# A change to a kernel

A Trainium2 kernel in raw Bass. Each change is traced through the code before it is run; then its result is given, and at the end why.

## The inputs

From the reference program:

~~~python
kernel_name = 'mk_prb_d1_jaxref_r8_18aa20'
~~~

The reference program's inputs, by name, type and shape:

~~~text
L0_attn_x: float32 [2, 1024, 256]
L0_attn_wq_down: float32 [256, 192]
L0_attn_wq_nope: float32 [192, 2048]
L0_attn_wq_rope: float32 [192, 1024]
L0_attn_wkv_down: float32 [256, 64]
L0_attn_wv_up: float32 [64, 3072]
L0_attn_wk_nope: float32 [64, 2048]
L0_attn_wk_rope: float32 [64, 1024]
L0_attn_wo: float32 [3072, 256]
L0_ffn_gate_w: float32 [32, 256]
L0_ffn_w_gate_proj: float32 [32, 96, 256]
L0_ffn_w_up_proj: float32 [32, 96, 256]
L0_ffn_w_down_proj: float32 [32, 256, 96]
~~~

## The kernel

This version passes the check below. Parts that the changes do not touch are left out, as marked.

~~~python
import numpy as np
import concourse.bass as bass
import concourse.mybir as mybir
from contextlib import ExitStack
F32 = mybir.dt.float32
F32R = mybir.dt.float32r
BF16 = mybir.dt.bfloat16
ALU = mybir.AluOpType
ACT = mybir.ActivationFunctionType
AXX = mybir.AxisListType.X
B, T, C = 2, 1024, 256
N = B * T
H, DN, DR = 16, 128, 64
D = DN + DR
QR, KVR = 192, 64
E, I, TOPK = 32, 96, 8
P = 128
NT = N // P
CH = 512
NCH = N // CH
TPC = CH // P
PAIRS = H // 2
# ... lines 23 to 27 left out
def ge(engine, semaphore, value):
    if not isinstance(value, int) or value > 0:
        engine.wait_ge(semaphore, value)
def tensors(nc, ctx, specs):
    return [ctx.enter_context(nc.sbuf_tensor(name, shape, dt)) for name, shape, dt in specs]
# ... lines 33 to 40 left out
def prepare(nc, d, keep):
    ctx = ExitStack()
    with ctx:
        ident = keep["ident"]
        x, xn, wl, wkg, stats, mv, var, std, rinv, tmp = tensors(nc, ctx, [
# ... lines 46 to 49 left out
        xT, = tensors(nc, ctx, [("xT", [P, 2, N], F32)])
        ps_t = [[ctx.enter_context(nc.psum_tensor(f"ps_t{h}{k}", [P, CH], F32)) for k in range(2)] for h in range(2)]
        ps_l = [ctx.enter_context(nc.psum_tensor(f"ps_l{k}", [P, CH], F32)) for k in range(3)]
        ps_n = ctx.enter_context(nc.psum_tensor("ps_n", [P, CH], F32))
        sem = lambda name: ctx.enter_context(nc.semaphore(name))
        x_loaded = [sem(f"x_loaded{g}") for g in range(NCH)]
        wkg_loaded = sem("wkg_loaded")
        y_zeroed, ident_loaded, consts16_done, folded = sem("y_zeroed"), sem("ident_loaded"), sem("consts16_done"), sem("folded")
        weights_loaded, stats_done, aggregated, norm_step = sem("weights_loaded"), sem("stats_done"), sem("aggregated"), sem("norm_step")
        std_done, normed, transposed, xT_ready = sem("std_done"), sem("normed"), sem("transposed"), sem("xT_ready")
        latent_ready, natural_ready = sem("latent_ready"), sem("natural_ready")
        hi_copied, lo_done, ahead_loaded, xT_stored = sem("hi_copied"), sem("lo_done"), sem("ahead_loaded"), sem("xT_stored")
        block = ctx.enter_context(nc.Block())
        xv = d["x"].rearrange("(n p) c -> p n c", p=P)
        @block.sync
        def _(sp):
# ... lines 66 to 75 left out
            for g in range(NCH):
                sp.wait_ge(xT_ready, 2 * (g + 1))
                sp.dma_start(d["xT"][:, :, g * CH:(g + 1) * CH], xT[:, :, g * CH:(g + 1) * CH]).then_inc(xT_stored, 16)
# ... lines 79 to 81 left out
        def _(dve):
            def normalise(g):
                tiles = range(g * TPC, (g + 1) * TPC)
                q = slice(g * TPC, (g + 1) * TPC)
                dve.wait_ge(x_loaded[g], 16)
                for t in tiles:
                    nc.vector.bn_stats(stats[:, t, :], x[:, t, :]).then_inc(stats_done, 1)
                dve.wait_ge(stats_done, TPC * (g + 1))
                for t in tiles:
                    nc.vector.bn_aggr(mv[:, t, :], stats[:, t, :]).then_inc(aggregated, 1)
                dve.wait_ge(aggregated, TPC * (g + 1))
                nc.vector.tensor_scalar(var[:, q], mv[:, q, 1], EPS, None, ALU.add).then_inc(norm_step, 1)
                dve.wait_ge(std_done, g + 1)
                nc.vector.reciprocal(rinv[:, q], std[:, q]).then_inc(norm_step, 1)
                dve.wait_ge(norm_step, 6 * g + 2)
                nc.vector.tensor_tensor(tmp[:, q], rinv[:, q], rinv[:, q], ALU.mult).then_inc(norm_step, 1)
                dve.wait_ge(norm_step, 6 * g + 3)
                nc.vector.tensor_tensor(tmp[:, q], tmp[:, q], var[:, q], ALU.mult).then_inc(norm_step, 1)
                dve.wait_ge(norm_step, 6 * g + 4)
                nc.vector.tensor_scalar(tmp[:, q], tmp[:, q], -0.5, 1.5, ALU.mult, ALU.add).then_inc(norm_step, 1)
                dve.wait_ge(norm_step, 6 * g + 5)
                nc.vector.tensor_tensor(rinv[:, q], rinv[:, q], tmp[:, q], ALU.mult).then_inc(norm_step, 1)
                dve.wait_ge(norm_step, 6 * g + 6)
                for t in tiles:
                    nc.vector.tensor_scalar(xn[:, t, :], x[:, t, :], mv[:, t, 0:1], rinv[:, t:t + 1],
                                            ALU.subtract, ALU.mult).then_inc(normed, 1)
            def low_parts(g):
                s = slice(g * CH, (g + 1) * CH)
                b, c = g // 2, g % 2
                cs = slice(c * CH, (c + 1) * CH)
                for count, lo, ps, hi in (
# ... lines 113 to 118 left out
                    nc.vector.tensor_tensor(lo, ps, hi.bitcast(F32), ALU.subtract).then_inc(lo_done, 1)
            def split_first_weights():
# ... lines 121 to 126 left out
                nc.vector.tensor_tensor(keep["rlo"][:, :], raw, keep["rhi"][:, :].bitcast(F32), ALU.subtract).then_inc(keep["a_split"], 1)
                nc.vector.tensor_tensor(keep["llo"][:, :], ps_t[0][0][:, 0:256], keep["lhi"][:, :].bitcast(F32), ALU.subtract).then_inc(keep["a_split"], 1)
            for g in range(NCH):
                normalise(g)
# ... lines 131 to 139 left out
        def _(act):
# ... lines 141 to 144 left out
            def take_xT(g):
                act.wait_ge(transposed, 2 * TPC * (g + 1))
                for k in range(2):
                    nc.scalar.activation(xT[:, k, g * CH:(g + 1) * CH], ps_t[g % 2][k][:, :], ACT.Copy).then_inc(xT_ready, 1)
# ... lines 149 to 152 left out
            for g in range(NCH):
                s = slice(g * CH, (g + 1) * CH)
# ... lines 155 to 159 left out
                cs = slice(c * CH, (c + 1) * CH)
# ... lines 161 to 178 left out
        def _(pe):
            pe.wait_ge(ident_loaded, 16)
            def turn(g):
                ge(pe, xT_ready, 2 * (g - 1))
# ... lines 183 to 189 left out
            for g in range(NCH):
                s = slice(g * CH, (g + 1) * CH)
# ... lines 192 to 194 left out
                for m, lows in ((2, 3), (0, 4), (1, 5)):
                    ge(pe, lo_done, 5 * (g - 1) + lows if g else 0)
                    ge(pe, hi_copied, 7 * (g - 1) + lows if g else 0)
# ... lines 198 to 201 left out
                ge(pe, hi_copied, 7 * g)
# ... lines 203 to 213 left out
UNITS = ROUND // CH
SLOTS = 3
UP_AT, DOWN_AT, TW = C, 2 * C, 3 * C
TURN_EXPERTS = SLOTS * P // I
assert TURN_EXPERTS * I == SLOTS * P and IT % SLOTS == 0
def load_routing(sp, d, to, slot, turn, loaded):
    for expert in range(slot * P // I, (slot * P + P - 1) // I + 1):
        first, end = max(0, expert * I - slot * P), min(P, (expert + 1) * I - slot * P)
        source = d["wT"][bass.ds(turn * TURN_EXPERTS + expert, 1), :].broadcast_to([end - first, ROUND])
        sp.dma_start(to[first:end, :], source).then_inc(loaded, 16)
ROUTED = 16 * 2
STEPS = 12
PROLOGUE = ["QR0", "KR0", "QL0", "QR1", "KR1", "QL1"]
STAGE = ["QR0", "KR0", "QR1", "KR1", "Lp", "QL0", "QL1", "L0", "Yp0", "Yp1", "B", "WA", "Y0", "Y1"]
def misc_order(first=False, last=False):
    got = []
    for b in range(B):
        for name in STAGE:
            if (name in ("B", "WA") and b) or (first and b == 0 and name in ("Lp", "Yp0", "Yp1")):
                continue
            if last and (name == "WA" or (b and name in PROLOGUE)):
                continue
            got.append((b, name))
    return got
FIRST, LATER, LAST = misc_order(first=True), misc_order(), misc_order(last=True)
AFTER_FIRST = len(PROLOGUE) + len(FIRST)
BEFORE_LAST = AFTER_FIRST + len(LATER) * (PAIRS - 2)
def misc(i, b, name):
    if b is None:
        n = PROLOGUE.index(name)
        return n, n % 2
    if isinstance(i, int) and i == 0:
        n = len(PROLOGUE) + FIRST.index((b, name))
        return n, n % 2
    if isinstance(i, int) and i == PAIRS - 1:
        n = BEFORE_LAST + LAST.index((b, name))
        return n, n % 2
    pos = LATER.index((b, name))
    if isinstance(i, int):
        n = AFTER_FIRST + len(LATER) * (i - 1) + pos
        return n, n % 2
    return i * len(LATER) + (AFTER_FIRST - len(LATER) + pos), (AFTER_FIRST + pos) % 2
def misc_predecessor(i, b, name):
# ... lines 257 to 262 left out
    at = (LAST if isinstance(i, int) and i == PAIRS - 1 else LATER).index((b, name)) - 2
    if at >= 0 and isinstance(i, int) and i == PAIRS - 1:
        return (i, *LAST[at])
    return (i, *LATER[at]) if at >= 0 else (i - 1, *LATER[at])
assert len(LATER) % 2 == 0
def step_of(k):
    c, j = (0, k) if k < TPC else (1, k - TPC)
    return c, j, max(0, j * P - c * CH), j * P >= c * CH
# ... lines 271 to 278 left out
def pieces():
    got = [(e, t, 0, (t + 1) * P) for e in range(2) for t in range(TPC)]
    for t in range(TPC, 2 * TPC):
        for e in range(2):
            got += [(e, t, 0, CH), (e, t, CH, (t + 1) * P - CH)]
    return got
PIECES = pieces()
NP = len(PIECES)
PIECE_AT = dict(zip([(5, 3)] + [(k, n) for k in (6, 7, 8, 9, 10) for n in range(4)] + [(11, n) for n in range(3)],
                    range(NP)))
assert len(PIECE_AT) == NP
SIDE = {(0, 0): ["QR0"], (0, 1): ["KR0"], (1, 0): ["QR1"], (1, 1): ["KR1"], (2, 0): ["Lp"], (2, 1): ["QL0"], (3, 1): ["QL1"],
        (4, 1): ["L0"], (6, 0): ["Yp0"], (6, 1): ["Yp1"], (7, 0): ["B"], (7, 1): ["WA"], (10, 0): ["Y0"], (10, 1): ["Y1"]}
assert [x for at in sorted(SIDE) for x in SIDE[at]] == STAGE
U = 2 * STEPS
TURNS = {1: (0, 1), 4: (2, 3)}
def is_first(i):
    return isinstance(i, int) and i == 0
def is_last(i, b=None):
    return isinstance(i, int) and i == PAIRS - 1 and b in (None, B - 1)
def attend(nc, d, keep):
    ctx = ExitStack()
    with ctx:
        khi, klo, kvn = keep["khi"], keep["klo"], keep["kvn"]
        qhi, qlo = ([[ctx.enter_context(nc.sbuf_tensor(f"q{w}{b}{e}", [P, T], F32R)) for e in range(2)] for b in range(B)]
                    for w in ("hi", "lo"))
        cosv, sinv, ident, ones, raw_a, raw_b = (keep[n] for n in ("cosv", "sinv", "ident", "ones", "raw_a", "raw_b"))
        ident16, ones16, mask16, rhi, rlo, lhi, llo = (keep[n] for n in ("ident16", "ones16", "mask16", "rhi", "rlo", "lhi", "llo"))
        rest, shifted, top, total = tensors(nc, ctx, [
            ("rest", [P, NT, E], F32), ("shifted", [P, NT, E], F32), ("top", [P, NT, 8], F32), ("total", [P, NT], F32)])
# ... lines 309 to 317 stand in the diff
        yacc = keep["yacc"]
        bank = lambda name: ctx.enter_context(nc.psum_tensor(name, [P, CH], F32))
        ps_s = [bank(f"ps_s{k}") for k in range(3)]
        ps_m = [bank(f"ps_m{k}") for k in range(2)]
        ps_m5 = ps_m + ps_s
        ps_o = bank("ps_o")
        ps_x = [bank(f"ps_x{k}") for k in range(2)]
        sem = lambda name: ctx.enter_context(nc.semaphore(name))
        a_loaded, b_loaded = sem("a_loaded"), sem("b_loaded")
        route_step, route_exp = sem("route_step"), sem("route_exp")
        scores_ready, exp_done, pv_done = sem("scores_ready"), sem("exp_done"), sem("pv_done")
        misc_ready = sem("misc_ready")
        piece_ready, piece_max, halves_joined = sem("piece_ready"), sem("piece_max"), sem("halves_joined")
        shift0_done, shift1_done = sem("shift0_done"), sem("shift1_done")
        a_split, b_split = keep["a_split"], sem("b_split")
        w_transposed, w_rows, w_stored = sem("w_transposed"), sem("w_rows"), sem("w_stored")
# ... lines 334 to 339 stand in the diff
        def pairs_loop(engine, body):
            body(0)
            with engine.Fori(1, PAIRS - 1) as i:
                body(i)
            body(PAIRS - 1)
        def probs(k, e):
            c, j, off, _ = step_of(k)
            if j == 0:
                return first[:, c, e, off:]
            return ring[:, ring_of(k)[0], e, off:]
        def sums(s, c, j, e):
            return (sum_pool if e else sum_dve), s * 10 + (3 + j if c else j)
        def consumed(i, b, name):
            s = 0 if b is None else i * 2 + b
            t = 0 if b is None else s + 1
            if name in ("QR0", "KR0", "QR1", "KR1"):
                return rope_in, t * 8 + 2 * (2 * int(name[2]) + (name[0] == "K")) + 2
            if name in ("QL0", "QL1"):
                return latent_lo, t * 4 + 2 * int(name[2]) + 2
            if name == "WA":
                return a_split, (0 if b is None else i + 1) * 4 + 4
            if name == "B":
                return b_split, i * 2 + 2
            if name in ("L0", "Lp"):
                return rec_done, s * 2 + (name == "L0")
            return y_added, (s * 4 + int(name[1]) + 1 if name[1] != "p" else (s - 1) * 4 + 2 + int(name[2]) + 1)
        @block.sync
        def _(sp):
            with sp.Fori(0, PAIRS - 1) as i:
# ... lines 369 to 372 left out
            sp.wait_ge(a_loaded, 16 * (PAIRS - 1))
            sp.wait_ge(b_loaded, 16 * (PAIRS - 1))
            sp.wait_ge(rope_sum, 4 * B * PAIRS)
            sp.dma_start(keep["xtf"][:, :, :], d["xT"][:, :, 0:ROUND]).then_inc(keep["xT_loaded"], 16)
            sp.wait_ge(a_split, 4 * PAIRS)
            sp.wait_ge(rope_in, 8 * B * PAIRS)
# ... lines 379 to 391 left out
        def _(pe):
            def side(i, b, name, products):
                _, x = misc(i, b, name)
# ... lines 395 to 397 left out
                products(ps_x[x]).then_inc(misc_ready, 1)
            def fold_a(i, b, p):
                ge(pe, a_loaded, p * 16)
                side(i, b, "WA", lambda out: fold_nope(nc, raw_a, out))
            def fold_b(i, b):
                ge(pe, b_loaded, i * 16)
# ... lines 404 to 410 left out
                side(i, b, "B", products)
            def project(i, b, name, p, to_b):
                c = int(name[2])
                s = slice((2 * to_b + c) * CH, (2 * to_b + c + 1) * CH)
# ... lines 415 to 420 left out
                if name == "QR0" and b != 0:
# ... lines 422 to 427 left out
            def piece(s, n, b):
                e, t, k0, keys = PIECES[n]
                prologue = isinstance(s, int) and s == 0
                ge(pe, piece_max, n - len(ps_m5) + 1 if prologue else s * NP + n - 1)
# ... lines 432 to 442 left out
            def scores(s, b, k, e):
# ... lines 444 to 457 left out
                ge(pe, exp_done, u - 2)
                out = ps_s[(2 * k + e) % 3]
                q = slice(c * CH + off, (c + 1) * CH)
                kk = slice(j * P, (j + 1) * P)
                nc.tensor.matmul(out[:, off:], ones16[:, :], shift[:, c, e, off:], start=True, stop=False)
# ... lines 463 to 467 left out
            def values(s, b, k, alone=False):
                c, j, off, _ = step_of(k)
                last = k in (TPC - 1, STEPS - 1)
                if j == 0:
                    ge(pe, o_copied, s * 2 + c)
# ... lines 473 to 477 left out
            def turn_weights(chunks):
                pe.wait_ge(route_step, 2 * NT + 6)
                pe.wait_ge(piece_max, B * PAIRS * NP)
                for g in chunks:
                    ge(pe, w_rows, g - 1)
# ... lines 483 to 485 left out
            def row_sums(i, b, name, s, c):
                for e in range(2):
                    pe.wait_ge(*sums(s, c, 7 if c else 3, e))
                def products(out):
                    for e in range(2):
                        mm = nc.tensor.matmul(out[64 * e:64 * e + 64, :], ones[:, 0:64], first[:, c, e, :], start=True, stop=True)
                    return mm
                side(i, b, name, products)
            def project_out(i, b, name, s, c, m):
                pe.wait_ge(b_split, i * 2 + 2 if name[1] != "p" or b else i * 2)
                pe.wait_ge(olo_done, s * 2 + c + 1)
                def products(out):
                    cols = slice(m * P, (m + 1) * P)
                    nc.tensor.matmul(out[:, :], bhi[:, cols], ohi[:, :], start=True, stop=False)
                    nc.tensor.matmul(out[:, :], bhi[:, cols], olo[:, :], start=False, stop=False)
                    return nc.tensor.matmul(out[:, :], blo[:, cols], ohi[:, :], start=False, stop=True)
                side(i, b, name, products)
            def body(i):
                for b in range(B):
                    s = i * 2 + b
                    earlier = b == 1 or not is_first(i)
                    p = i + 1 if b else i
                    for k in range(STEPS):
                        def side_work(half):
                            for name in SIDE.get((k, half), ()):
                                if is_last(i) and (name == "WA" or (b and name in PROLOGUE)):
                                    continue
                                if name in ("B", "WA"):
                                    if b == 0:
                                        fold_b(i, b) if name == "B" else fold_a(i, b, i + 1)
                                elif name == "Lp":
                                    if earlier:
                                        row_sums(i, b, name, s - 1, 1)
                                elif name == "L0":
                                    row_sums(i, b, name, s, 0)
                                elif name[:2] == "Yp":
                                    if earlier:
# ... lines 523 to 537 left out
                        elif earlier:
# ... lines 539 to 549 left out
            s = 2 * PAIRS - 1
            values(s, 1, STEPS - 1, alone=True)
            n = BEFORE_LAST + len(LAST)
# ... lines 553 to 555 left out
            for e in range(2):
                mm = nc.tensor.matmul(ps_x[n % 2][64 * e:64 * e + 64, :], ones[:, 0:64], first[:, 1, e, :], start=True, stop=True)
            mm.then_inc(misc_ready, 1)
            pe.wait_ge(olo_done, 2 * s + 2)
            for m in range(2):
                out, cols = ps_x[(n + 1 + m) % 2], slice(m * P, (m + 1) * P)
                nc.tensor.matmul(out[:, :], bhi[:, cols], ohi[:, :], start=True, stop=False)
                nc.tensor.matmul(out[:, :], bhi[:, cols], olo[:, :], start=False, stop=False)
                nc.tensor.matmul(out[:, :], blo[:, cols], ohi[:, :], start=False, stop=True).then_inc(misc_ready, 1)
        @block.scalar
        def _(act):
            def exponent(s, k, e):
# ... lines 568 to 570 left out
                if j:
                    _, before = ring_of(k)
                    ge(act, pv_done, s * U + 2 * before + e + 1)
# ... lines 574 to 579 left out
                    ge(act, *sums(sb, cb, jb, e))
                nc.scalar.activation(probs(k, e), ps_s[(2 * k + e) % 3][:, off:], ACT.Exp, scale=SCALE).then_inc(exp_done, 1)
            def first_free(i, b, c):
                if c == 0:
                    if b == 1:
                        act.wait_ge(misc_ready, misc(i, 0, "L0")[0] + 1)
                    elif not is_first(i):
                        act.wait_ge(misc_ready, misc(i, 0, "QR0")[0] - 2)
                elif b == 1 or not is_first(i):
                    act.wait_ge(misc_ready, misc(i, b, "Lp")[0] + 1)
            def latent_hi(i, b, c, to_b):
                n, x = misc(i, b, f"QL{c}")
                act.wait_ge(misc_ready, n + 1)
                cs = slice(c * CH, (c + 1) * CH)
                nc.scalar.activation(qhi[to_b][1][0:64, cs], ps_x[x][0:64, :], ACT.Copy).then_inc(hi_done, 1)
                nc.scalar.activation(qhi[to_b][0][64:P, cs], ps_x[x][64:P, :], ACT.Copy).then_inc(hi_done, 1)
            def rope_hi(s, c, to_b):
                cs = slice(c * CH, (c + 1) * CH)
                for g, to in ((2 * c, qhi), (2 * c + 1, khi)):
                    act.wait_ge(rope_sum, s * 4 + g + 1)
                    nc.scalar.activation(to[to_b][0][0:64, cs], t1[0:64, g, :], ACT.Copy).then_inc(hi_done, 1)
                    nc.scalar.activation(to[to_b][1][64:P, cs], t1[64:P, g, :], ACT.Copy).then_inc(hi_done, 1)
            def shift_matrix(s, c, e):
                if c == 0:
                    act.wait_ge(piece_max, s * NP + 8)
                    ge(act, scores_ready, (s - 1) * U + 8)
                else:
                    act.wait_ge(halves_joined, s + 1)
                    ge(act, scores_ready, s * U)
                for t in range(TPC):
# ... lines 610 to 615 stand in the diff
                nc.scalar.activation(oe[:, :], ps_o[:, :], ACT.Copy).then_inc(o_copied, 1)
            def out_hi(s, c, last_y):
                act.wait_ge(on_done, s * 2 + c + 1)
                if last_y is not None:
                    act.wait_ge(misc_ready, last_y + 1)
                nc.scalar.activation(ohi[:, :], on[:, :], ACT.Copy).then_inc(ohi_done, 1)
            def body(i):
                for b in range(B):
                    s = i * 2 + b
                    earlier = b == 1 or not is_first(i)
                    for k in range(STEPS):
# ... lines 627 to 635 stand in the diff
                            shift_matrix(s, 1, k - 1)
                        if k == 3:
                            if not is_last(i, b):
                                latent_hi(i, b, 1, 1 - b)
                                rope_hi(s + 1, 0, 1 - b)
                        if k == 4:
                            copy_out(s, 0)
                            if earlier:
                                last = misc(i, 0, "Y1")[0] if b else misc(i, 0, "QR0")[0] - 1
# ... lines 645 to 647 left out
                        if k == 7:
                            out_hi(s, 0, misc(i, b, "Yp1")[0] if earlier else None)
                        if k in (8, 9) and not is_last(i, b):
                            shift_matrix(s + 1, 0, k - 8)
                        if is_last(i, b) and k - 1 in TURNS:
                            for g in TURNS[k - 1]:
                                act.wait_ge(rope_lo, 8 * B * PAIRS)
                                act.wait_ge(w_transposed, g + 1)
                                nc.scalar.activation(wst[:, g * CH:(g + 1) * CH], ps_m[g % 2][0:E, :], ACT.Copy).then_inc(w_rows, 1)
                        if is_last(i, b) and k in (6, 7):
                            act.wait_ge(keep["xT_loaded"], 16)
                            nc.scalar.activation(keep["xhi"][k - 6][:, 0:ROUND], keep["xtf"][:, k - 6, :], ACT.Copy).then_inc(keep["x_hi"], 1)
                        if is_last(i, b) and k == 8:
                            act.wait_ge(keep["w_loaded"][0], 16)
                            nc.scalar.activation(keep["whi"][0], keep["raw"][0], ACT.Copy).then_inc(keep["expert_hi"], 1)
# ... lines 663 to 668 stand in the diff
            for e in range(2):
                shift_matrix(0, 0, e)
# ... lines 671 to 676 stand in the diff
            def rope_products(i, b, name, g, s):
                n, x = misc(i, b, name)
                c = g // 2
                ge(dve, rope_lo, (s - 1) * 8 + 2 * g + 2)
                dve.wait_ge(misc_ready, n + 1)
                nc.vector.tensor_tensor(t1[:, g, :], ps_x[x][:, :], cosv[:, c * CH:(c + 1) * CH], ALU.mult).then_inc(rope_in, 1)
                nc.vector.stream_shuffle(sh[:, g, :], ps_x[x][:, :], PAIRSWAP).then_inc(rope_in, 1)
            def latent_low(i, b, c, s, to_b):
                _, x = misc(i, b, f"QL{c}")
                cs = slice(c * CH, (c + 1) * CH)
                dve.wait_ge(hi_done, s * 12 + (6 if b is None else 2) * c + 2)
                nc.vector.tensor_tensor(qlo[to_b][1][0:64, cs], ps_x[x][0:64, :], qhi[to_b][1][0:64, cs].bitcast(F32),
                                        ALU.subtract).then_inc(latent_lo, 1)
                nc.vector.tensor_tensor(qlo[to_b][0][64:P, cs], ps_x[x][64:P, :], qhi[to_b][0][64:P, cs].bitcast(F32),
                                        ALU.subtract).then_inc(latent_lo, 1)
            def split_a(i, b, p):
                n, x = misc(i, b, "WA")
                ge(dve, a_loaded, p * 16)
                nc.vector.tensor_copy(rhi[:, :], raw_a[:, 640:1024]).then_inc(a_split, 1)
                dve.wait_ge(misc_ready, n + 1)
                nc.vector.tensor_copy(lhi[:, :], ps_x[x][:, 0:256]).then_inc(a_split, 1)
                dve.wait_ge(a_split, p * 4 + 2)
                nc.vector.tensor_tensor(rlo[:, :], raw_a[:, 640:1024], rhi[:, :].bitcast(F32), ALU.subtract).then_inc(a_split, 1)
                nc.vector.tensor_tensor(llo[:, :], ps_x[x][:, 0:256], lhi[:, :].bitcast(F32), ALU.subtract).then_inc(a_split, 1)
            def split_b(i, b):
                n, x = misc(i, b, "B")
                dve.wait_ge(misc_ready, n + 1)
                nc.vector.tensor_copy(bhi[:, :], ps_x[x][:, 0:256]).then_inc(b_split, 1)
                dve.wait_ge(b_split, i * 2 + 1)
                nc.vector.tensor_tensor(blo[:, :], ps_x[x][:, 0:256], bhi[:, :].bitcast(F32), ALU.subtract).then_inc(b_split, 1)
            def join_halves(s):
                dve.wait_ge(piece_max, s * NP + NP)
                ge(dve, shift1_done, s * 8)
                nc.vector.tensor_tensor(nm1c[:, :], nm1[:, 0, :], nm1[:, 1, :], ALU.min).then_inc(halves_joined, 1)
            def maximum(s, n):
                e, t, k0, keys = PIECES[n]
                dve.wait_ge(piece_ready, s * NP + n + 1)
                if n == 0:
                    ge(dve, shift0_done, s * 8)
                if n == 8:
                    ge(dve, halves_joined, s)
                col = e * TPC + t % TPC
                to = nm0[:, col:col + 1] if t < TPC else nm1[:, int(k0 > 0), col:col + 1]
                bank = ps_m5[n % len(ps_m5)] if isinstance(s, int) and s == 0 else ps_m[n % 2]
                nc.vector.tensor_reduce(out=to, in_=bank[:, 0:keys], axis=AXX, op=ALU.max, negate=True).then_inc(piece_max, 1)
            def add_probs(s, k):
                c, j, off, _ = step_of(k)
                dve.wait_ge(exp_done, s * U + 2 * k + 1)
                if j == 1:
                    dve.wait_ge(pv_done, s * U + 2 * (k - 1) + 1)
# ... lines 727 to 740 stand in the diff
                at = slice(b * T + c * CH, b * T + (c + 1) * CH)
                nc.vector.tensor_tensor(yacc[:, m, at], yacc[:, m, at], ps_x[x][:, :], ALU.add).then_inc(y_added, 1)
            def rope(i, b, c, s):
                for g, name in ((2 * c, f"QR{c}"), (2 * c + 1, f"KR{c}")):
                    rope_products(i, b, name, g, s)
            def rotate_first():
                for g in range(2):
                    dve.wait_ge(rope_in, 2 * g + 2)
                    nc.vector.tensor_tensor(sh[:, g, :], sh[:, g, :], sinv[:, 0:CH], ALU.mult).then_inc(rope_sin, 1)
                for g in range(2):
                    dve.wait_ge(rope_sin, g + 1)
                    nc.vector.tensor_tensor(t1[:, g, :], t1[:, g, :], sh[:, g, :], ALU.add).then_inc(rope_sum, 1)
            def body(i):
                for b in range(B):
                    s = i * 2 + b
                    earlier = b == 1 or not is_first(i)
                    for k in range(STEPS):
                        if k == 0:
# ... lines 759 to 766 stand in the diff
                            add_out(*misc(i, b, "Yp1"), s - 1, 1 - b, 1, 1)
                        if k == 7 and b == 0:
                            split_b(i, b)
                        if k == 4 and b and is_first(i):
                            route_weights()
                        for slot in range(4):
                            if (k, slot) in PIECE_AT and not is_last(i, b):
                                maximum(s + 1, PIECE_AT[k, slot])
                            if slot == 2:
                                if k == 6 and earlier:
                                    add_out(*misc(i, b, "Yp0"), s - 1, 1 - b, 1, 0)
                                if k == 7 and b == 0 and not is_last(i):
                                    split_a(i, b, i + 1)
                            if k == 10 and slot in (0, 2):
# ... lines 781 to 788 stand in the diff
                if part == 0:
                    for t in range(NT):
                        nc.vector.max(top[:, t, :], logits[:, t, :]).then_inc(route_step, 1)
                elif part == 1:
                    dve.wait_ge(route_step, NT)
                    nc.vector.tensor_tensor(shifted[:, :, :], logits[:, :, :], top[:, :, 0:1].broadcast_to([P, NT, E]),
                                            ALU.subtract).then_inc(route_step, 1)
                else:
                    for t in range(NT):
                        nc.vector.match_replace(rest[:, t, :], top[:, t, :], logits[:, t, :], MASKED * 64).then_inc(route_step, 1)
            def route_weights():
# ... lines 800 to 803 left out
                nc.vector.tensor_tensor(rest[:, :, :], rest[:, :, :], shifted[:, :, :], ALU.mult).then_inc(route_step, 1)
# ... lines 805 to 807 left out
                nc.vector.reciprocal(total[:, :], total[:, :]).then_inc(route_step, 1)
                dve.wait_ge(route_step, 2 * NT + 5)
                nc.vector.tensor_tensor(w2[:, :, :], rest[:, :, :], total[:, :].rearrange("p (n o) -> p n o", o=1).broadcast_to([P, NT, E]),
                                        ALU.mult).then_inc(route_step, 1)
            rope(0, None, 0, 0)
            rotate_first()
            latent_low(0, None, 0, 0, 0)
            rope(0, None, 1, 0)
            latent_low(0, None, 1, 0, 0)
            for n in range(NP):
                maximum(0, n)
            pairs_loop(dve, body)
            s = 2 * PAIRS - 1
# ... lines 821 to 827 stand in the diff
                add_out(n + 1 + m, (n + 1 + m) % 2, s, 1, 1, m)
        @block.gpsimd
        def _(pool):
            def rope_sum_of(s, g):
                c = g // 2
                pool.wait_ge(rope_in, s * 8 + 2 * g + 2)
                nc.gpsimd.tensor_tensor(sh[:, g, :], sh[:, g, :], sinv[:, c * CH:(c + 1) * CH], ALU.mult).then_inc(rope_sin, 1)
                pool.wait_ge(rope_sin, s * 4 + g + 1)
                nc.gpsimd.tensor_tensor(t1[:, g, :], t1[:, g, :], sh[:, g, :], ALU.add).then_inc(rope_sum, 1)
            def rope_low(s, g, to_b, before):
                c = g // 2
                cs = slice(c * CH, (c + 1) * CH)
# ... lines 840 to 846 left out
                for e, rows in ((0, slice(0, 64)), (1, slice(64, P))):
                    ge(pool, rope_lo, s * 8 + 2 * g + e)
                    nc.gpsimd.tensor_tensor(lo[to_b][e][rows, cs], t1[rows, g, :], hi[to_b][e][rows, cs].bitcast(F32),
                                            ALU.subtract).then_inc(rope_lo, 1)
                pool.wait_ge(rope_lo, s * 8 + 2 * g + 2)
            def add_probs(s, k):
                c, j, off, _ = step_of(k)
                pool.wait_ge(exp_done, s * U + 2 * k + 2)
                if j == 1:
                    pool.wait_ge(pv_done, s * U + 2 * (k - 1) + 2)
# ... lines 857 to 862 stand in the diff
            def body(i):
                for b in range(B):
                    s = i * 2 + b
                    earlier = b == 1 or not is_first(i)
                    if not is_last(i, b):
                        rope_sum_of(s + 1, 0)
# ... lines 869 to 880 stand in the diff
                        else:
                            before = sums(s, 1, k - TPC, 1)
                        if is_last(i, b) and k in (8, 9):
                            pool.wait_ge(keep["x_hi"], k - 7)
                            nc.gpsimd.tensor_tensor(keep["xlo"][k - 8][:, 0:ROUND], keep["xtf"][:, k - 8, :],
                                                    keep["xhi"][k - 8][:, 0:ROUND].bitcast(F32), ALU.subtract).then_inc(keep["x_lo"], 1)
                        if k in (5, 6, 8, 9) and not is_last(i, b):
                            rope_low(s + 1, k - 5 if k < 7 else k - 6, 1 - b, before)
            for g in (2, 3):
                rope_sum_of(0, g)
# ... lines 891 to 896 stand in the diff
        yacc, w2, ident = keep["yacc"], keep["w2"], keep["ident"]
        xtf, xhi, xlo = (keep[name] for name in ("xtf", "xhi", "xlo"))
        raw, whi, wlo, routing = (list(keep[name]) for name in ("raw", "whi", "wlo", "routing"))
        for held, name, width, dt in ((raw, "raw", TW, F32), (whi, "whi", TW, F32R), (wlo, "wlo", TW, F32R),
                                      (routing, "routing", ROUND, F32)):
            for q in range(len(held), SLOTS):
                held.append(ctx.enter_context(nc.sbuf_tensor(f"{name}{q}", [P, width], dt))[:, :])
        xres, yout = tensors(nc, ctx, [
            ("xres", [P, NT, C], F32), ("yout", [P, NT, C], F32)])
        gs, hf, hh, hl = tensors(nc, ctx, [
            ("gs", [P, 2, CH], F32), ("hf", [P, 2, CH], F32), ("hh", [P, 2, CH], F32R), ("hl", [P, 2, CH], F32R)])
        bank = lambda name: ctx.enter_context(nc.psum_tensor(name, [P, CH], F32))
        ps_y = [[bank(f"ps_y{m}{c}") for c in range(UNITS)] for m in range(2)]
        ps_g, ps_u, ps_t = bank("ps_g"), bank("ps_u"), [bank(f"ps_tr{k}") for k in range(2)]
        sem = lambda name: ctx.enter_context(nc.semaphore(name))
        x_loaded, res_loaded, w_loaded = keep["xT_loaded"], sem("res_loaded"), keep["w_loaded"]
        routing_loaded = keep["routing_loaded"]
        x_hi, x_lo, expert_hi, expert_lo = (keep[n] for n in ("x_hi", "x_lo", "expert_hi", "expert_lo"))
        gate_ready, up_ready, silu_done, gated, h_done, h_hi, h_lo, down_done = (
            sem("gate_ready"), sem("up_ready"), sem("silu_done"), sem("gated"), sem("h_done"),
            sem("h_hi"), sem("h_lo"), sem("down_done"))
        y_summed, y_transposed, y_final, stored = sem("y_summed"), sem("y_transposed"), sem("y_final"), sem("stored")
        block = ctx.enter_context(nc.Block())
# ... lines 920 to 961 left out
        def _(pe):
            def down(r, i, q, c, first):
                pe.wait_ge(h_lo, i * (SLOTS * UNITS) + (r * UR + q * UNITS + c + 1))
                if first:
                    ge(pe, y_summed, (r - 1) * 4 + 2 * c + 2 if r else 0)
                for m in range(2):
                    cols = slice(DOWN_AT + m * P, DOWN_AT + (m + 1) * P)
                    nc.tensor.matmul(ps_y[m][c][:, :], whi[q][:, cols], hh[:, c, :], start=first, stop=False, skip_group_check=True)
# ... lines 970 to 972 left out
            def turn_back(r, c):
                pe.wait_ge(y_summed, r * 4 + 2 * c + 2)
                for t in range(c * TPC, (c + 1) * TPC):
                    ge(pe, y_final, r * TR + t - t % 2 - 2)
# ... lines 977 to 980 left out
            for r in range(ROUNDS):
                pe.wait_ge(x_lo, 2 * r + 2)
                def body(i):
                    for q in range(SLOTS):
                        for c in range(UNITS):
                            n = i * (SLOTS * UNITS) + (r * UR + q * UNITS + c)
                            tokens = slice((r * UNITS + c) * CH, (r * UNITS + c + 1) * CH)
                            if c == 0:
                                pe.wait_ge(expert_lo, i * SLOTS + (r * IT + q + 1))
                            ge(pe, silu_done, n)
                            for out_ps, w0, done in ((ps_g, 0, gate_ready), (ps_u, UP_AT, up_ready)):
                                if done is up_ready:
                                    ge(pe, h_done, n)
# ... lines 994 to 1015 left out
        def _(act):
# ... lines 1017 to 1020 left out
            def split_weights(turn, q, n):
                act.wait_ge(w_loaded[q], turn * 16 + 16)
                ge(act, down_done, n * UNITS - UNITS * (SLOTS - 1))
                nc.scalar.activation(whi[q], raw[q], ACT.Copy).then_inc(expert_hi, 1)
            for r in range(ROUNDS):
                def body(i):
                    for q in range(SLOTS):
                        for c in range(UNITS):
                            n = i * (SLOTS * UNITS) + (r * UR + q * UNITS + c)
                            act.wait_ge(gate_ready, n + 1)
                            ge(act, h_done, n - 1)
# ... lines 1032 to 1040 left out
        def _(dve):
            def split_x(r):
                for k in range(2):
                    dve.wait_ge(x_hi, 2 * r + k + 1)
                    at = slice(r * ROUND, (r + 1) * ROUND)
                    nc.vector.tensor_tensor(xlo[k][:, at], xtf[:, k, :], xhi[k][:, at].bitcast(F32), ALU.subtract).then_inc(x_lo, 1)
            def split_weights(q, n):
                dve.wait_ge(expert_hi, n + 1)
                nc.vector.tensor_tensor(wlo[q], raw[q], whi[q].bitcast(F32), ALU.subtract).then_inc(expert_lo, 1)
# ... lines 1050 to 1056 left out
            for r in range(ROUNDS):
                def body(i):
                    for q in range(SLOTS):
                        for c in range(UNITS):
# ... lines 1061 to 1063 left out
                            nc.vector.tensor_tensor(gs[:, c, :], gs[:, c, :], routing[q][:, c * CH:(c + 1) * CH], ALU.mult).then_inc(gated, 1)
                            dve.wait_ge(gated, n + 1)
                            dve.wait_ge(up_ready, n + 1)
                            ge(dve, h_lo, n - 1)
                            nc.vector.tensor_tensor(hf[:, c, :], gs[:, c, :], ps_u[:, :], ALU.mult).then_inc(h_done, 1)
# ... lines 1069 to 1076 left out
                for c in range(UNITS):
                    dve.wait_ge(down_done, (r + 1) * UR - (UNITS - 1 - c))
                    for m in range(2):
                        at = slice(r * ROUND + c * CH, r * ROUND + (c + 1) * CH)
# ... lines 1081 to 1084 left out
        def _(pool):
            for r in range(ROUNDS):
                def body(i):
                    for q in range(SLOTS):
                        for c in range(UNITS):
                            n = i * (SLOTS * UNITS) + (r * UR + q * UNITS + c)
                            pool.wait_ge(h_hi, n + 1)
                            ge(pool, down_done, n - 1)
                            nc.gpsimd.tensor_tensor(hl[:, c, :], hf[:, c, :], hh[:, c, :].bitcast(F32), ALU.subtract).then_inc(h_lo, 1)
                tiles_loop(pool, body)
def build(nc, d, out):
    ctx = ExitStack()
    with ctx:
        keep = {}
        for name, shape, dt in (("ident", [P, P], F32), ("w2", [P, NT, E], F32), ("yacc", [P, 2, N], F32),
# ... lines 1100 to 1102 left out
            keep[name] = ctx.enter_context(nc.sbuf_tensor(name, shape, dt))
# ... lines 1104 to 1108 left out
        for name in ("xT_loaded", "x_hi", "x_lo", "expert_hi", "expert_lo"):
            keep[name] = ctx.enter_context(nc.semaphore(name))
        keep["routing_loaded"] = [ctx.enter_context(nc.semaphore(f"routing_loaded{q}")) for q in range(SLOTS)]
        keep["w_loaded"] = [ctx.enter_context(nc.semaphore(f"w_loaded{q}")) for q in range(SLOTS)]
        with ExitStack() as inner:
# ... lines 1114 to 1118 left out
            for w in ("khi", "klo"):
                keep[w] = [[keep["keys0"][:, 2 * (w == "klo") + e, :] for e in range(2)]]
                keep[w] += [[inner.enter_context(nc.sbuf_tensor(f"{w}{b}{e}", [P, T], F32R)) for e in range(2)] for b in range(1, B)]
# ... lines 1122 to 1125 left out
def laid_out(inputs):
# ... lines 1127 to 1134 left out
    a = np.zeros((PAIRS, P, 1024), np.float32)
    b = np.zeros((PAIRS, 96, 1280), np.float32)
    for p in range(PAIRS):
# ... lines 1138 to 1167 left out
def kernel(**inputs):
# ... lines 1169 to 1178 left out
    return r.results[0]["out_0"].reshape(B, T, C)
~~~

## The check

Each version is built for the chip and then run in the instruction-level simulator with its race detector on. The run must end, and the outputs must be finite and agree with the reference within bounds. A version can fail by a data race, a semaphore race, a deadlock, NaN or inf, wrong values, a read of memory that it has not written, or a refusal by the build. The simulator fills memory that was never written with NaN and refuses most reads of bytes that still belong to an earlier tile. The race detector takes semaphore waits and drains, with what follows from them, as order. Queue order serves between TensorE's matmuls and transposes, except in the row-tile case below; on another engine it does not order a compute instruction's write after an earlier compute instruction's read, whatever the distance. It also counts as data races, when nothing orders them, two engines on one PSUM bank and 32-partition quadrant, reads included; two matmuls from different row tiles of one tiling mode into one bank and quadrant; and two Pool instructions in which different Q7 cores both read or both write the same 16 partitions, the cores being counted from each operand's start partition. A wait on an engine's compute instruction covers its earlier compute instructions. Most reads of SBUF or PSUM bytes last written under another tensor's name are refused, padding included.

## Change 1, to the kernel above

~~~diff
--- before.py
+++ after.py
@@ -309,9 +309,9 @@
         logits, w2 = keep["logits"], keep["w2"]
         bhi, blo = tensors(nc, ctx, [("bhi", [P, 256], F32R), ("blo", [P, 256], F32R)])
         sh = keep["xtf"][:, :, :].rearrange("p k (g c) -> p (k g) c", c=CH)
-        t1, first, ring, shift, oe, rec, on, ohi, olo = tensors(nc, ctx, [
+        t1, first, ring, shift, oe, rec, checked, on, ohi, olo = tensors(nc, ctx, [
             ("t1", [P, 4, CH], F32), ("first", [P, 2, 2, CH], F32), ("ring", [P, RING, 2, CH], F32),
-            ("shift", [P, 2, 2, CH], BF16), ("oe", [P, CH], F32), ("rec", [P, CH], F32), ("on", [P, CH], F32),
+            ("shift", [P, 2, 2, CH], BF16), ("oe", [P, CH], F32), ("rec", [P, CH], F32), ("checked", [P, CH], F32), ("on", [P, CH], F32),
             ("ohi", [P, CH], F32R), ("olo", [P, CH], F32R)])
         wst = t1[0:E, :, :].rearrange("p g c -> p (g c)")
         nm0, nm1, nm1c = tensors(nc, ctx, [("nm0", [P, 8], F32), ("nm1", [P, 2, 8], F32), ("nm1c", [P, 8], F32)])
@@ -334,6 +334,7 @@
         rope_in, rope_sin, rope_sum = sem("rope_in"), sem("rope_sin"), sem("rope_sum")
         hi_done, latent_lo, rope_lo = sem("hi_done"), sem("latent_lo"), sem("rope_lo")
         sum_pool, sum_dve = sem("sum_pool"), sem("sum_dve")
+        ln_done, guess_done, o_scaled = sem("ln_done"), sem("guess_done"), sem("o_scaled")
         o_copied, rec_done, on_done, ohi_done, olo_done, y_added = (sem("o_copied"), sem("rec_done"), sem("on_done"),
                                                                     sem("ohi_done"), sem("olo_done"), sem("y_added"))
         block = ctx.enter_context(nc.Block())
@@ -610,6 +611,12 @@
                     m = (nm1c if c else nm0)[:, e * TPC + t:e * TPC + t + 1]
                     nc.scalar.activation(shift[:, c, e, t * P:(t + 1) * P], ident[:, :], ACT.Copy, scale=m).then_inc(
                         shift1_done if c else shift0_done, 1)
+            def guess_reciprocal(n, x, s, c):
+                act.wait_ge(misc_ready, n + 1)
+                ge(act, on_done, s * 2 + c)
+                nc.scalar.activation(rec[:, :], ps_x[x][:, :], ACT.Ln).then_inc(ln_done, 1)
+                act.wait_ge(ln_done, s * 2 + c + 1)
+                nc.scalar.activation(rec[:, :], rec[:, :], ACT.Exp, scale=-1.0).then_inc(guess_done, 1)
             def copy_out(s, c):
                 act.wait_ge(pv_done, s * U + (U if c else 8))
                 ge(act, on_done, s * 2 + c)
@@ -627,9 +634,13 @@
                         if k in (0, TPC):
                             first_free(i, b, k // TPC)
                         exponent(s, k, 0)
+                        if k == 5:
+                            guess_reciprocal(*misc(i, b, "L0"), s, 0)
                         if k == 3 and not is_last(i, b):
                             latent_hi(i, b, 0, 1 - b)
                         exponent(s, k, 1)
+                        if k == 2 and earlier:
+                            guess_reciprocal(*misc(i, b, "Lp"), s - 1, 1)
                         if k == 0 and earlier:
                             copy_out(s - 1, 1)
                         if k in (1, 2):
@@ -663,6 +674,7 @@
                         if k == 9 and b == 0 and not earlier:
                             act.wait_ge(route_step, NT + 1)
                             nc.scalar.activation(shifted[:, :, :], shifted[:, :, :], ACT.Exp).then_inc(route_exp, 1)
+            nc.scalar.preload_act_table_set("natural_log_exp_and_others")
             for c in range(2):
                 latent_hi(0, None, c, 0)
                 rope_hi(0, c, 0)
@@ -671,6 +683,8 @@
             pairs_loop(act, body)
             s = 2 * PAIRS - 1
             copy_out(s, 1)
+            n = BEFORE_LAST + len(LAST)
+            guess_reciprocal(n, n % 2, s, 1)
             out_hi(s, 1, BEFORE_LAST + len(LAST) - 1)
         @block.vector
         def _(dve):
@@ -727,14 +741,14 @@
                 else:
                     dve.wait_ge(*sums(s, c, j - 1, 0))
                 nc.vector.tensor_tensor(first[:, c, 0, off:], first[:, c, 0, off:], probs(k, 0), ALU.add).then_inc(sum_dve, 1)
-            def normalise(n, x, s, c):
+            def check_reciprocal(n, x, s, c):
                 dve.wait_ge(misc_ready, n + 1)
-                ge(dve, on_done, s * 2 + c)
-                nc.vector.reciprocal(rec[:, :], ps_x[x][:, :]).then_inc(rec_done, 1)
+                dve.wait_ge(guess_done, s * 2 + c + 1)
+                nc.vector.tensor_tensor(checked[:, :], ps_x[x][:, :], rec[:, :], ALU.mult).then_inc(rec_done, 1)
+            def normalise(s, c):
                 dve.wait_ge(rec_done, s * 2 + c + 1)
-                dve.wait_ge(o_copied, s * 2 + c + 1)
-                ge(dve, olo_done, s * 2 + c)
-                nc.vector.tensor_tensor(on[:, :], oe[:, :], rec[:, :], ALU.mult).then_inc(on_done, 1)
+                dve.wait_ge(o_scaled, s * 2 + c + 1)
+                nc.vector.scalar_tensor_tensor(on[:, :], checked[:, :], 2.0, on[:, :], ALU.subtract, ALU.mult, reverse0=True).then_inc(on_done, 1)
             def add_out(n, x, s, b, c, m):
                 dve.wait_ge(misc_ready, n + 1)
                 ge(dve, y_added, s * 4 + 2 * c + m - 4)
@@ -759,8 +773,10 @@
                             join_halves(s)
                         if k < 2 and not is_last(i, b):
                             rope(i, b, k, s + 1)
-                        if k == 2 and earlier:
-                            normalise(*misc(i, b, "Lp"), s - 1, 1)
+                        if k == 3 and earlier:
+                            check_reciprocal(*misc(i, b, "Lp"), s - 1, 1)
+                        if k == 4 and earlier:
+                            normalise(s - 1, 1)
                         if k in (3, 4) and not is_last(i, b):
                             latent_low(i, b, k - 3, s + 1, 1 - b)
                         if k == 7 and earlier:
@@ -781,8 +797,9 @@
                                 add_out(*misc(i, b, f"Y{slot // 2}"), s, b, 0, slot // 2)
                         if k % TPC or k > TPC:
                             add_probs(s, k)
-                        if k == 4:
-                            normalise(*misc(i, b, "L0"), s, 0)
+                        if k == 5:
+                            check_reciprocal(*misc(i, b, "L0"), s, 0)
+                            normalise(s, 0)
                         if k in (6, 7, 8) and b == 0 and is_first(i):
                             route_choice(k - 6)
             def route_choice(part):
@@ -821,7 +838,8 @@
             n = BEFORE_LAST + len(LAST)
             dve.wait_ge(keep["expert_hi"], 1)
             nc.vector.tensor_tensor(keep["wlo"][0], keep["raw"][0], keep["whi"][0].bitcast(F32), ALU.subtract).then_inc(keep["expert_lo"], 1)
-            normalise(n, n % 2, s, 1)
+            check_reciprocal(n, n % 2, s, 1)
+            normalise(s, 1)
             dve.wait_ge(ohi_done, s * 2 + 2)
             nc.vector.tensor_tensor(olo[:, :], on[:, :], ohi[:, :].bitcast(F32), ALU.subtract).then_inc(olo_done, 1)
             for m in range(2):
@@ -857,6 +875,11 @@
                 else:
                     pool.wait_ge(*sums(s, c, j - 1, 1))
                 nc.gpsimd.tensor_tensor(first[:, c, 1, off:], first[:, c, 1, off:], probs(k, 1), ALU.add).then_inc(sum_pool, 1)
+            def scale_out(s, c):
+                pool.wait_ge(guess_done, s * 2 + c + 1)
+                pool.wait_ge(o_copied, s * 2 + c + 1)
+                ge(pool, olo_done, s * 2 + c)
+                nc.gpsimd.tensor_tensor(on[:, :], oe[:, :], rec[:, :], ALU.mult).then_inc(o_scaled, 1)
             def out_low(s, c):
                 pool.wait_ge(ohi_done, s * 2 + c + 1)
                 nc.gpsimd.tensor_tensor(olo[:, :], on[:, :], ohi[:, :].bitcast(F32), ALU.subtract).then_inc(olo_done, 1)
@@ -869,12 +892,16 @@
                         rope_sum_of(s + 1, 1)
                     for k in range(1, TPC):
                         add_probs(s, k)
+                        if k == 2 and earlier:
+                            scale_out(s - 1, 1)
                         if k < 3 and not is_last(i, b):
                             rope_sum_of(s + 1, k + 1)
                     if earlier:
                         out_low(s - 1, 1)
                     for k in range(TPC + 1, STEPS):
                         add_probs(s, k)
+                        if k == 5:
+                            scale_out(s, 0)
                         if k == 7:
                             out_low(s, 0)
                             before = (olo_done, s * 2 + 1)
@@ -891,6 +918,7 @@
             for g in range(4):
                 rope_low(0, g, 0, (rope_sum, 4))
             pairs_loop(pool, body)
+            scale_out(2 * PAIRS - 1, 1)
 def mix(nc, d, keep, out):
     ctx = ExitStack()
     with ctx:
~~~

### Trace

1. Hunks in order.
 - New SBUF tensor `checked` [P,512] F32, 2 KiB per partition.
 - New semaphores `ln_done`, `guess_done`, `o_scaled`.
 - ACT gains `guess_reciprocal`: `ps_x[x]` to `rec` by Ln, then `rec` to `rec` by Exp with scale -1. It is called at k=5 for L0, at k=2 for Lp and in the tail. A table preload is added.
 - DVE `normalise` splits into `check_reciprocal` (`ps_x`*`rec` to `checked`, `rec_done`) and `normalise` (in place on `on`, `on_done`). Lp moves from k=2 to k=3 and k=4; L0 moves from k=4 to k=5.
 - Pool gains `scale_out` (`oe`*`rec` to `on`, `o_scaled`) at k=2, at k=5 and after the loop.

2. Arithmetic. With r = exp(-ln x), `on` = oe*r. Then `ALU.subtract, ALU.mult, reverse0=True` with scalar 2.0 makes (2 - x*r)*on, one Newton step. An error e in r leaves about e squared. The sums x come from exponentials shifted by the row maximum, so they are of order 1 up to about 1024, and Ln has no zero or negative input. The Exp returns about 1/x. Finite and accurate.

3. Counts. First trip s=0: L0 makes guess number 1; `check` and `scale_out` wait for `guess_done` 0*2+0+1=1. At s=1, Lp calls with s-1=0, c=1: wait 2. Middle, s=6: Lp of 5 is number 12, L0 of 6 is number 13. Last: tail s=15, c=1 waits 32. ACT, DVE and Pool each make 16 L0 and 16 Lp items in the same order. Every semaphore has one incrementing engine.

4. Is `rec` overwritten while read? Its readers are DVE `check` and Pool `scale_out`. The next Ln waits `ge(act, on_done, s * 2 + c)`. The `on_done` of the previous item follows waits on `rec_done` and on `o_scaled`, hence both reads. The Exp reads the Ln output after `act.wait_ge(ln_done, s * 2 + c + 1)`. Ordered.

5. `checked` on DVE: queue order would not order the next write after the earlier read. The chain does: check n waits guess n, guess n waits `on_done` n-1, which is signalled by the instruction that reads the old `checked`. The read in `normalise` waits `rec_done`. First read follows the write under that name.

6. `on`: Pool writes after `ge(pool, olo_done, s * 2 + c)`. The earlier `olo` read `on` and waited for `ohi_done`, so ACT's read is also covered. The tail waits 31, made by `out_low(15,0)` at Pool k=7. DVE's in-place update waits `o_scaled`; ACT's `out_hi` waits `on_done`. `oe`: `copy_out` still waits `on_done`, which now follows the Pool read through `o_scaled`. The removed DVE waits `o_copied` and `olo_done` reappear in `scale_out`; the removed `on_done` wait reappears in `guess_reciprocal`.

7. PSUM. ACT and DVE both read `ps_x[x]`, which the collision rule of the Trainium skill's PSUM page counts for reads too. DVE waits `guess_done`, after the Ln. PE's reuse rule from `consumed` is `rec_done, s * 2 + (name == "L0")`; `rec_done` now follows both reads. The side guard's lines are left out, but that count is unchanged. In the tail, the write into bank n%2 at m=1 follows `pe.wait_ge(olo_done, 2 * s + 2)`, later than both reads.

8. Does the Lp move deadlock? PE issues Lp at (2,0), and QL1, two positions later in the same bank, at (3,1). QL1 needs `rec_done` from DVE k=3; that needs DVE `add_probs(s,2)` and ACT's guess after `exponent(s,2,1)`. Neither needs PE beyond step 2's scores and values. ACT k=3's `latent_hi(1)` waits for QL1, later than the guess in ACT's order. No cycle there.

9. `on_done` for Lp now comes at DVE k=4. ACT at k=4 `copy_out(s,0)` needs `on_done` 2s. DVE gets there after `add_probs(s,3)` and the k=3 `latent_low`, whose `hi_done` is from ACT k=3. It also needs Pool's `scale_out(s-1,1)` after `add_probs(s,2)`, which needs guess (ACT k=2), `o_copied` (ACT k=0) and `olo_done` from the previous k=7. All lie behind ACT k=4. PE's `values` at k=4 needs that copy, and nothing above needs those values.

10. L0: PE row sums at (4,1) need DVE and Pool sums of step 3 and `latent_lo` of QL0 from DVE k=3. ACT's guess sits between the two exponents of k=5 and waits only for that. Pool at k=5: `add_probs(s,5)` needs `exponent(s,5,1)` and `pv_done` of step 4. The tail's `values(s, 1, STEPS - 1, alone=True)` shows a lag of one step, so step 4's values fall in PE step 5. `scale_out(s,0)` then has its guess and `o_copied` 2s+1 from ACT k=4.

11. The tightest place: DVE now frees L0's bank at the end of k=5, behind `maximum(s + 1, 0)` at slot (5,3). PE's Yp1 at (6,1) reuses that bank. Would PE reach piece 0 only after Yp1? `PIECE_AT` puts piece 0 at (5,3); PE's placement lines are left out, so its use of the same table is only suggested. If followed, piece 0 precedes (6,1). Its `qhi` operand and the rope rows of `khi` come from ACT's `latent_hi` and `rope_hi` at k=3, which need nothing from DVE k=5. The printed lines show no cycle. `normalise(s,0)` itself then feeds `out_hi(s,0)` at ACT k=7.

12. First pass i=0,b=0 has no Lp or Yp; after L0 its bank goes to WA at (7,1), later still. In the last pass QL items are missing: Lp, L0, Yp0, Yp1 alternate and Yp0 waits on Lp, freed at DVE k=3. Tail: ACT copies, guesses, then `out_hi`; Pool scales after its loop; DVE checks and normalises. None of these waits for a later one in the order copy, guess, scale and check, normalise, `out_hi`.

13. Legality. Pool operands are all SBUF. The DVE check has one PSUM input; `scalar_tensor_tensor` has two SBUF inputs at partition 0. The Trainium skill's ScalarE page names `natural_log_exp_and_others` as holding exp and ln, so the preload fits. The skill does not say how the preload call is built. Space grows by 2 KiB; the total cannot be formed from the printed lines.

14. Weighing. No race, miscount or cycle was found. The riskiest new access is the Ln overwrite of `rec`, closed by `ge(act, on_done, s * 2 + c)`. Residual doubt lies in the unseen PE piece placement at step 5 and in SBUF space. The forecast is a pass.

Verdict before the run: it passes the check (chance of passing: 83 in 100).

### Result

The version passed the check. It also gave the right result on a Trainium2 chip.

## Why change 1 passed

A near version deadlocked:

~~~text
DeadlockException: Deadlock detected!
simulate(): machine quiescent with 42 timeline(s) still parked — deadlock:
  core 0 I-2877: parked on SemWait { wait: SyncWait { sync_type: semaphore, id: 139, ant_name: Some("scores_ready"), wait_mode: sem_ge_imm, wait_value: Some(28), wait_reg: None }, receive_overhead_ns: 4 }
  core 0 I-4128: parked on SemWait { wait: SyncWait { sync_type: semaphore, id: 142, ant_name: Some("misc_ready"), wait_mode: sem_ge_imm, wait_value: Some(21), wait_reg: None }, receive_overhead_ns: 7 }
[cut]
~~~

From that version to this one (the hunks that bear on the fault; 6 others are left out):

~~~diff
--- before.py
+++ after.py
@@ -225,5 +225,5 @@
 STEPS = 12
 PROLOGUE = ["QR0", "KR0", "QL0", "QR1", "KR1", "QL1"]
-STAGE = ["QR0", "Lp", "KR0", "QR1", "KR1", "QL0", "QL1", "L0", "Yp0", "Yp1", "B", "WA", "Y0", "Y1"]
+STAGE = ["QR0", "KR0", "QR1", "KR1", "Lp", "QL0", "QL1", "L0", "Yp0", "Yp1", "B", "WA", "Y0", "Y1"]
 def misc_order(first=False, last=False):
     got = []
@@ -288,5 +288,5 @@
                     range(NP)))
 assert len(PIECE_AT) == NP
-SIDE = {(0, 0): ["QR0"], (0, 1): ["Lp", "KR0"], (1, 0): ["QR1"], (1, 1): ["KR1"], (2, 1): ["QL0"], (3, 1): ["QL1"],
+SIDE = {(0, 0): ["QR0"], (0, 1): ["KR0"], (1, 0): ["QR1"], (1, 1): ["KR1"], (2, 0): ["Lp"], (2, 1): ["QL0"], (3, 1): ["QL1"],
         (4, 1): ["L0"], (6, 0): ["Yp0"], (6, 1): ["Yp1"], (7, 0): ["B"], (7, 1): ["WA"], (10, 0): ["Y0"], (10, 1): ["Y1"]}
 assert [x for at in sorted(SIDE) for x in SIDE[at]] == STAGE
@@ -773,6 +774,8 @@
                         if k < 2 and not is_last(i, b):
                             rope(i, b, k, s + 1)
-                        if k == 2 and earlier:
-                            normalise(*misc(i, b, "Lp"), s - 1, 1)
+                        if k == 3 and earlier:
+                            check_reciprocal(*misc(i, b, "Lp"), s - 1, 1)
+                        if k == 4 and earlier:
+                            normalise(s - 1, 1)
                         if k in (3, 4) and not is_last(i, b):
                             latent_low(i, b, k - 3, s + 1, 1 - b)
~~~

The riskiest place is the reuse of Lp's `ps_x` bank, which `consumed` frees by `rec_done`. DVE must issue that release before it waits for an item queued behind the bank. Here `SIDE` puts Lp at (2,0), and the next item in its bank is QL1 at (3,1). DVE runs `check_reciprocal` at `if k == 3 and earlier:`, and first waits on QL1's results in `latent_low` at k=4.

The near version issued Lp straight after QR0. In its s=1 the items are QR0 17, Lp 18, KR0 19, QR1 20, so QR1 takes Lp's bank. DVE's `rope` at k=1 waits `misc_ready` 21, the value in the message, while the `rec_done` that frees Lp's bank comes only from `normalise` at k=2 on the same queue. PE therefore cannot fill QR1's bank and DVE cannot reach the release. The parked `scores_ready` 28 is 24+2+1+1, likely ACT's exponent for s=1, k=1, e=1, held up behind PE. PE's own wait is cut from the message, so its part is likely.

The deciding rule comes from the code: the bank order in `misc` and `consumed` against DVE's program order.

The trace in hindsight. Step 8 decided it: it names QL1 as the item behind Lp and follows `rec_done` back without a cycle. It omits DVE's own waits around the release, `rope` at k=0 and 1 and QL1's `latent_low` at k=4. Step 14 names the `rec` overwrite as riskiest; the near run points to the bank release instead. Step 3 is false: "Every semaphore has one incrementing engine". `olo_done` is raised by Pool in `out_low` and by DVE in the tail, and `rope_sum` by both as well; the statement holds for the three new ones. Step 10 says that ACT's guess waits only for the row sums; it also waits for `on_done` 2s, which `copy_out(s,0)` at ACT k=4 has already met, so its conclusion stands. Steps 10 and 11 rest partly on left-out PE lines. The pass settles the doubts over piece placement, space and the preload.

To carry over. When the instruction that frees a shared PSUM bank changes place, number the items per bank and check that the freeing engine waits for no item queued behind that bank before it issues the release.
